# A change to a kernel

A Trainium2 kernel in raw Bass. Each change is traced through the code before it is run; then its result is given, and at the end why.

## The inputs

From the reference program:

~~~python
kernel_name = 'mk_perceiver_d1_seqx_r2_0e7c76'
~~~

The reference program's inputs, by name, type and shape:

~~~text
x: float32 [8, 128, 512]
ctx_1024: float32 [8, 2048, 512]
L0_xattn_wq: float32 [512, 512]
L0_xattn_wk: float32 [512, 512]
L0_xattn_wv: float32 [512, 512]
L0_xattn_wo: float32 [512, 512]
L0_xattn_rel_bias: float32 [32, 16]
L0_attn_ln1_w: float32 [512]
L0_attn_ln2_w: float32 [512]
L0_attn_Wq: float32 [512, 512]
L0_attn_Wk: float32 [512, 512]
L0_attn_Wv: float32 [512, 512]
L0_attn_Wg: float32 [512, 512]
L0_attn_Wo: float32 [512, 512]
L0_attn_gamma: float32 [16]
L0_attn_gn_w: float32 [512]
L0_attn_gn_b: float32 [512]
L0_attn_gate_w: float32 [1408, 512]
L0_attn_up_w: float32 [1408, 512]
L0_attn_down_w: float32 [512, 1408]
L0_ffn_w_router: float32 [512, 8]
L0_ffn_b_router: float32 [8]
L0_ffn_w1: float32 [8, 512, 2048]
L0_ffn_b1: float32 [8, 2048]
L0_ffn_w2: float32 [8, 2048, 512]
L0_ffn_b2: float32 [8, 512]
~~~

## The kernel

This version passes the check below. Parts that the changes do not touch are left out, as marked.

~~~python
from contextlib import ExitStack
import concourse.bass as bass
from concourse import mybir
F32 = mybir.dt.float32
F32R = mybir.dt.float32r
I32 = mybir.dt.int32
U32 = mybir.dt.uint32
ALU = mybir.AluOpType
ACT = mybir.ActivationFunctionType
AX = mybir.AxisListType
P = 128
B, T, D = 8, 128, 512
# ... lines 13 to 18 left out
C = SRC // CS
# ... lines 20 to 24 left out
E = 8
F = 2048
FT = F // P
Q = FT // 4
MT = B * T // P + E
RING_BANKS = 5
# ... lines 31 to 51 left out
def ring_plan():
    place, user, last, count = {}, {}, {}, 0
    for t in range(STEPS):
# ... lines 55 to 57 left out
        for kind, n in turn:
            if 0 <= n < LAST_T:
                for j in range(HG):
                    at = count % RING_BANKS
                    place[kind, HG * n + j] = at
                    user[kind, HG * n + j] = last.get(at, ("none", 0))
                    last[at] = (kind, HG * n + j)
# ... lines 65 to 73 left out
def attention_phase(nc, env):
    bank = env["bank"]
    ring, misc, kv_bank, o_bank = bank[0:RING_BANKS], bank[5], bank[6], bank[7]
    ident = env["ident"]
    with ExitStack() as ctx:
        def sb(name, shape, dt=F32):
            return ctx.enter_context(nc.sbuf_tensor(name, shape, dt))
        def sem(name):
            return ctx.enter_context(nc.semaphore(name))
        w_hi, w_lo, h_hi, h_lo = env["w_hi"], env["w_lo"], env["h_hi"], env["h_lo"]
        x_res, z, ln1 = env["x_res"], env["z"], env["ln1_sb"]
        r_mv, r_small, r_eps = env["r_mv"], env["r_small"], env["r_eps"]
        wkv_hi, wkv_lo = [w[:].rearrange("p s c n -> p (s c) n") for w in (w_hi, w_lo)]
        ctx_hi, ctx_lo = [h[:].rearrange("p c b t -> p (c b t)").rearrange("p (u c s) -> p u c s", u=2, c=DC)
                          for h in (h_hi, h_lo)]
# ... lines 89 to 92 left out
        bias = x_res[:, 0:4].rearrange("p b d -> p (b d)").rearrange("p (u j w) -> p u j w", u=2, j=HG)
        shift0 = x_res[:, 4:8].rearrange("p b d -> p (b d)").rearrange("p (u j s t) -> p u j s t", u=2, j=HG, s=2)
# ... lines 95 to 117 left out
        normed, turned, copied = sem("normed"), sem("turned"), sem("copied")
# ... lines 119 to 143 left out
        with nc.Block() as block:
            @block.sync
            def _(sp):
# ... lines 147 to 168 left out
                def load_shift0(i):
                    if i < 2:
                        sp.wait_ge(q_mm, B)
                    else:
                        last = (i - 2) // G * C * G + (i - 2) % G
                        sp.wait_ge(shifted, HG * (last + 1))
# ... lines 175 to 184 left out
                sp.dma_start(ident[:], env["ident_in"][:]).then_inc(ident_in, 16)
# ... lines 186 to 197 left out
                for t in range(STEPS):
# ... lines 199 to 222 left out
                    if t == BIAS_FREE:
                        sp.wait_ge(biased, HG * G * B)
                        sp.wait_ge(x_stored, 16 * (1 + B // 2))
                        sp.dma_start(x_res[:, 0:B // 2], env["x_dram"].rearrange("b t d -> t b d")[:, 0:B // 2]
# ... lines 227 to 230 left out
                    if t == SHIFT0_FREE:
                        sp.wait_ge(shifted, HG * (LAST_U + G))
                        sp.wait_ge(x_stored, 16 * B)
                        sp.dma_start(x_res[:, B // 2:B - 1], env["x_dram"].rearrange("b t d -> t b d")[:, B // 2:B - 1]
                                     ).then_inc(res_in[1], 16)
            @block.gpsimd
            def _(pool):
                def low_part(n, i):
                    pool.wait_ge(ctx_hi_done, n * DC + i + 1)
                    pool.tensor_tensor(ctx_lo[:, n % 2, i, :], raw[:, i % 2] if n else ctx0[:, i],
                                       ctx_hi[:, n % 2, i, :].bitcast(F32), ALU.subtract).then_inc(ctx_lo_done, 1)
                def first_shift(i):
                    pool.wait_ge(shift0_in[i % 2], 16 * (i // 2 + 1))
                    pool.wait_ge(shift_out, i + 1)
                    for s in range(2):
                        pool.tensor_tensor(shift0[:, i % 2, :, s, :], shift0[:, i % 2, :, s, :], shift[:, i % G],
                                           ALU.add).then_inc(shift0_done, 1)
                def add_up(u):
# ... lines 249 to 252 left out
                    if c == 0:
                        if b:
                            pool.wait_ge(total_mm, (b - 1) * G + g + 1)
                        pool.tensor_tensor(total[:, g], parts[0], parts[1], ALU.add).then_inc(add_step, 1)
                        parts = parts[2:]
                    for i, part in enumerate(parts):
                        pool.wait_ge(add_step, adds_done(u) - len(parts) + i)
                        pool.tensor_tensor(total[:, g], total[:, g], part, ALU.add).then_inc(add_step, 1)
# ... lines 261 to 274 left out
            def _(act):
                def high_part(n, i):
# ... lines 277 to 282 left out
                    act.activation(ctx_hi[:, n % 2, i, :], raw[:, i % 2] if n else ctx0[:, i], ACT.Copy
                                   ).then_inc(ctx_hi_done, 1)
                def keep_k(t):
# ... lines 286 to 291 left out
                    act.activation(k[:, n % C, g, :], kv_bank[:], ACT.Copy).then_inc(kv_out, 1)
                def keep_v(t):
# ... lines 294 to 297 left out
                    act.activation(v[:, n % (C + 1), g, :], (o_bank if t < LAG else kv_bank)[:], ACT.Copy
# ... lines 299 to 303 left out
                def keep_query(b):
                    act.wait_ge(q_mm, b + 1)
                    act.activation(q_home[b], misc[:].rearrange("p (g t) -> p g t", g=G), ACT.Copy).then_inc(q_done, 1)
                def high_weights(i):
                    act.wait_ge(wv_in if i else wk_in, 16)
                    for c in range(i * DC, (i + 1) * DC):
                        act.activation(wkv_hi[:, c, :], w_raw[:, c, :], ACT.Copy).then_inc(w_hi_done, 1)
                def keep_shift(i):
# ... lines 312 to 315 left out
                    act.activation(shift[:, g], misc[:].rearrange("p (j t) -> p j t", j=HG), ACT.Copy
# ... lines 317 to 323 left out
                def high_h(b):
                    act.wait_ge(turned, B + b + 1)
                    for c in range(DC):
                        cp = act.activation(h_hi[:, c, b, :], ring[b % RING_BANKS][:, c * T:(c + 1) * T], ACT.Copy,
# ... lines 328 to 333 left out
                for t in range(STEPS):
# ... lines 335 to 351 left out
                    if 0 <= t - RK_STEP < DC:
                        act.wait_ge(rk_in, 16)
                        act.wait_ge(kv_mm, 2 * LAST_T)
                        act.activation(w_hi[:, 0, t - RK_STEP, :], rk_raw[:, t - RK_STEP, :], ACT.Copy
# ... lines 356 to 362 left out
            def _(dve):
                def shift_scores(u):
# ... lines 365 to 373 left out
                    for j in range(HG):
# ... lines 375 to 377 left out
                        if c == 0:
                            i0 = 2
                            dve.tensor_tensor(pT[:, u % 2, j, 0:2], sc[:, 0:2], shift0[:, g % 2, j], ALU.add)
                        dve.tensor_tensor(pT[:, u % 2, j, i0:], sc[:, i0:],
                                          shift[:, g, j].unsqueeze(1).broadcast_to([P, ST - i0, T]), ALU.add
                                          ).then_inc(shifted, 1)
                def maxima(a):
                    m, g = divmod(a, G)
                    b, c = divmod(m, C)
                    for j in range(HG):
# ... lines 388 to 390 left out
                        if c == 0:
# ... lines 392 to 394 left out
                            dve.tensor_tensor(sc[:, 0:BW], sc[:, 0:BW], bias[:, i % 2, j, :], ALU.add
# ... lines 396 to 408 left out
                def divide(b):
                    dve.wait_ge(o_mm, (b + 1) * C * G)
                    dve.wait_ge(rinv_done, (b + 1) * G)
                    dve.tensor_tensor(aT[:], o_bank[:].rearrange("p (g t) -> p g t", g=G), aT[:], ALU.mult
                                      ).then_inc(o_done, 1)
                def residual(b):
                    dve.wait_ge(wo_mm, b + 1)
                    dve.wait_ge(x_in, 16 * (b + 1))
                    dve.tensor_tensor(x_row[:] if b < B - 1 else x_res[:, b, :], misc[:], x_row[:], ALU.add
                                      ).then_inc(x_done, 1)
                def moment(b):
# ... lines 420 to 423 left out
                    dve.bn_stats(stats[:, b, :], x_res[:, b, :]).then_inc(moments, 1)
                    dve.wait_ge(moments, MOMENT_AT[b])
                    dve.bn_aggr(r_mv[:, b, :], stats[:, b, :]).then_inc(moments, 1)
                def scales(part, first):
# ... lines 428 to 431 left out
                    dve.tensor_tensor(r_small[:, 4, part], r_small[:, 1, part], r_small[:, 1, part], ALU.mult
                                      ).then_inc(moments, 1)
                    dve.wait_ge(moments, n + 2)
                    dve.tensor_tensor(r_small[:, 2, part], r_small[:, 4, part], r_mv[:, part, 1], ALU.mult
                                      ).then_inc(moments, 1)
                def scales_end(part, first):
# ... lines 438 to 441 left out
                    dve.tensor_tensor(r_small[:, 6, part], r_small[:, 1, part], r_small[:, 5, part], ALU.mult
                                      ).then_inc(moments, 1)
                    dve.wait_ge(moments, n + 5)
                def normalise(b):
                    dve.tensor_scalar(normal[:, b, :], x_res[:, b, :], r_mv[:, b, 0:1], r_small[:, 6, b:b + 1],
                                      ALU.subtract, ALU.mult).then_inc(normed, 1)
                def low_h(b):
                    dve.wait_ge(h_hi_done, b + 1)
                    for c in range(DC):
                        lo = dve.scalar_tensor_tensor(out=h_lo[:, c, b, :], in0=ring[b % RING_BANKS][:, c * T:(c + 1) * T],
                                                      scalar=ln1[:, c:c + 1], in1=h_hi[:, c, b, :].bitcast(F32),
                                                      op0=ALU.mult, op1=ALU.subtract)
                    lo.then_inc(h_lo_done, 1)
                def low_weights(i):
                    for c in range(i * DC, (i + 1) * DC):
                        dve.wait_ge(w_hi_done, c + 1)
                        dve.tensor_tensor(wkv_lo[:, c, :], w_raw[:, c, :], wkv_hi[:, c, :].bitcast(F32), ALU.subtract
# ... lines 459 to 473 left out
                dve.tensor_scalar(table, misc[0:H, 0:BL], eps[0:H, 1:2], None, ALU.subtract).then_inc(table_done, 1)
# ... lines 475 to 477 left out
                for b in range(B):
                    dve.tensor_scalar(xs[:, b, :], xs[:, b, :], mv[:, b, 0:1], std[:, 1, b:b + 1], ALU.subtract, ALU.mult
                                      ).then_inc(normed, 1)
                for b in range(B):
                    dve.wait_ge(turned, b + 1)
                    dve.tensor_copy(xT[b // 4][:, b % 4], ring[b % RING_BANKS][:].rearrange("p (c t) -> p c t", c=DC)
                                    ).then_inc(copied, 1)
                for t in range(STEPS):
# ... lines 486 to 501 left out
                    if 0 <= t - RK_STEP - 1 < DC:
                        c = t - RK_STEP - 1
                        dve.wait_ge(w_hi_done, 2 * DC + c + 1)
                        dve.tensor_tensor(w_lo[:, 0, c, :], rk_raw[:, c, :], w_hi[:, 0, c, :].bitcast(F32), ALU.subtract
# ... lines 506 to 530 left out
            def _(pe):
# ... lines 532 to 559 left out
                def scores(a):
# ... lines 561 to 567 left out
                    if a == 0:
                        pe.wait_ge(copied, B)
# ... lines 570 to 612 left out
                def spread(i):
# ... lines 614 to 621 left out
                    for j in range(HG):
                        h = HG * g + j
                        mm = pe.transpose(misc[:, j * T:(j + 1) * T], mneg[:, h:h + 1].broadcast_to([P, P]), ident[:])
# ... lines 625 to 638 left out
                def turn_x():
                    pe.wait_ge(ident_in, 32)
                    for b in range(B):
                        pe.wait_ge(normed, b + 1)
                        if b >= RING_BANKS:
                            pe.wait_ge(copied, b - RING_BANKS + 1)
                        for c in range(DC):
                            mm = pe.transpose(ring[b % RING_BANKS][:, c * T:(c + 1) * T], xs[:, b, c * P:(c + 1) * P],
                                              ident[:])
                        mm.then_inc(turned, 1)
                def turn_h(b):
# ... lines 650 to 654 left out
                    for c in range(DC):
                        mm = pe.transpose(ring[b % RING_BANKS][:, c * T:(c + 1) * T], normal[:, b, c * P:(c + 1) * P],
                                          ident[:])
                    mm.then_inc(turned, 1)
                def query(b):
# ... lines 660 to 664 left out
                    pe.wait_ge(copied, b + 1)
# ... lines 666 to 710 left out
def retention_phase(nc, env):
    bank, ident, x_res, z = env["bank"], env["ident"], env["x_res"], env["z"]
# ... lines 713 to 715 left out
    SLOT = {name: i % 2 for i, (name, _) in enumerate(WEIGHTS)}
    NTH = {name: i for i, (name, _) in enumerate(WEIGHTS)}
    with ExitStack() as ctx:
        def sb(name, shape, dt=F32):
            return ctx.enter_context(nc.sbuf_tensor(name, shape, dt))
        def sem(name):
            return ctx.enter_context(nc.semaphore(name))
        h_hi, h_lo, w_hi, w_lo = env["h_hi"], env["h_lo"], env["w_hi"], env["w_lo"]
# ... lines 724 to 744 left out
        v_step = sem("r_v_step")
# ... lines 746 to 748 left out
        s_mm, p_done, y_mm, y_out = sem("r_s_mm"), sem("r_p_done"), sem("r_y_mm"), sem("r_y_out")
# ... lines 750 to 752 left out
        y_hi_done, y_lo_done = sem("r_y_hi"), sem("r_y_lo")
# ... lines 754 to 759 left out
        with nc.Block() as block:
            @block.sync
            def _(sp):
                for i, (name, src) in enumerate(WEIGHTS):
# ... lines 764 to 769 left out
            def _(pool):
                pool.dma_start(ahead[:], env["ahead_in"]).then_inc(c_in, 16)
                pool.dma_start(causal[:], env["causal_in"]).then_inc(c_in, 16)
                pool.dma_start(gam[:], env["gamma"].unsqueeze(0).broadcast_to([P, H])).then_inc(c_in, 16)
# ... lines 774 to 777 left out
            def _(act):
                def weights(name):
# ... lines 780 to 782 left out
                    for c in range(DC):
                        act.activation(w_hi[:, SLOT[name], c, :], w_raw[:, SLOT[name], c, :], ACT.Copy
                                       ).then_inc(w_hi_done, 1)
                weights("rq")
                act.wait_ge(v_step, 1)
# ... lines 788 to 790 left out
                act.wait_ge(v_step, 3)
# ... lines 792 to 795 left out
                for b in range(B):
# ... lines 797 to 802 left out
                    act.activation(yT[:, :, b, :], bank[6 + b % 2][:].rearrange("p (g t) -> p g t", g=G), ACT.Copy
                                   ).then_inc(y_out, 1)
# ... lines 805 to 810 left out
                for b in range(B):
                    act.wait_ge(gated, b + 1)
                    act.activation(h_hi[:, :, b, :], yT[:, :, b, :], ACT.Copy).then_inc(y_hi_done, 1)
# ... lines 814 to 820 left out
            def _(dve):
                count = [0]
                def step(ins):
                    count[0] += 1
                    ins.then_inc(v_step, 1)
                    dve.wait_ge(v_step, count[0])
                def weights(name):
                    for c in range(DC):
                        dve.wait_ge(w_hi_done, (NTH[name] - 1) * DC + c + 1)
                        dve.tensor_tensor(w_lo[:, SLOT[name], c, :], w_raw[:, SLOT[name], c, :],
                                          w_hi[:, SLOT[name], c, :].bitcast(F32), ALU.subtract).then_inc(w_lo_done, 1)
# ... lines 832 to 840 left out
                def decays():
                    dve.wait_ge(c_in, 96)
                    dve.tensor_scalar(gtmp[:, 0, :], gam[:], 0.0, None, ALU.min)
                    step(dve.scalar_tensor_tensor(out=gtmp[:, 1, :], in0=gam[:], scalar=-1.0, in1=gam[:], op0=ALU.mult,
                                                  op1=ALU.max))
                    dve.wait_ge(a_step, 2)
                    step(dve.tensor_tensor(gtmp[:, 1, :], gtmp[:, 0, :], gtmp[:, 3, :], ALU.subtract))
                    for h in range(H):
                        st = dve.tensor_scalar(decay[:, h, :], ahead[:], gtmp[:, 1, h:h + 1], None, ALU.mult)
                    step(st)
                for n, job in enumerate(jobs):
# ... lines 852 to 860 left out
                    if LAST_JOB["rk"] + 1 <= n < LAST_JOB["rk"] + 1 + B:
                        b = n - LAST_JOB["rk"] - 1
                        dve.tensor_scalar(z[:, b, :], x_res[:, b, :], mv[:, b, 0:1], small[:, 1, b:b + 1],
                                          ALU.subtract, ALU.mult)
                weights("ro")
                dve.wait_ge(a_step, 3)
                step(dve.tensor_tensor(decay[:], decay[:], causal[:].unsqueeze(1).broadcast_to([P, H, T]),
                                       ALU.mult))
                def weigh(b):
# ... lines 870 to 872 left out
                    for j in range(HG):
                        dve.tensor_tensor(pT[:, b % 2, j], bank[j][:].rearrange("p (g t) -> p g t", g=G),
                                          decay_of[:, j], ALU.mult).then_inc(p_done, 1)
                def pair_stats(b):
                    dve.wait_ge(y_out, b + 1)
# ... lines 878 to 891 left out
                step(dve.tensor_tensor(rows[:, 0, :], pmv[:, :, 0], bank[0][:, 0:G * B], ALU.subtract))
                step(dve.tensor_tensor(rows[:, 1, :], rows[:, 0, :], rows[:, 0, :], ALU.mult))
                step(dve.tensor_tensor(rows[:, 6, :], rows[:, 1, :], pmv[:, :, 1], ALU.add))
                moment = count[0]
                dve.wait_ge(a_step, 4)
                step(dve.reciprocal(rows[:, 3, :], rows[:, 2, :]))
                step(dve.tensor_tensor(rows[:, 4, :].rearrange("p (b g) -> p b g", g=G),
                                       rows[:, 3, :].rearrange("p (b g) -> p b g", g=G),
                                       gnw[:].unsqueeze(1).broadcast_to([P, B, G]), ALU.mult))
                step(dve.tensor_tensor(rows[:, 0, :], rows[:, 4, :], bank[0][:, 0:G * B], ALU.mult))
                step(dve.tensor_tensor(rows[:, 5, :].rearrange("p (b g) -> p b g", g=G),
                                       gnb[:].unsqueeze(1).broadcast_to([P, B, G]),
                                       rows[:, 0, :].rearrange("p (b g) -> p b g", g=G), ALU.subtract))
                assert moment == MOMENT, moment
                dve.wait_ge(gate_done, B)
                def gate(b):
                    for g in range(G):
                        m = b * G + g
                        sc = dve.tensor_scalar(yT[:, g, b, :], yT[:, g, b, :], rows[:, 4, m:m + 1],
                                               rows[:, 5, m:m + 1], ALU.mult, ALU.add)
                    sc.then_inc(scaled, 1)
                    dve.wait_ge(scaled, b + 1)
                    dve.tensor_tensor(yT[:, :, b, :], yT[:, :, b, :], gT[:, :, b, :], ALU.mult).then_inc(gated, 1)
                def gate_lo(b):
                    dve.wait_ge(y_hi_done, b + 1)
                    dve.tensor_tensor(h_lo[:, :, b, :], yT[:, :, b, :], h_hi[:, :, b, :].bitcast(F32), ALU.subtract
                                      ).then_inc(y_lo_done, 1)
                def keep(b):
                    dve.wait_ge(o_mm, b + 1)
                    dve.tensor_tensor(z[:, b, :], bank[2 + b % 2][:], z[:, b, :], ALU.add).then_inc(o_out, 1)
                    dve.wait_ge(o_out, b + 1)
                    dve.tensor_tensor(x_res[:, b, :], x_res[:, b, :], z[:, b, :], ALU.add)
# ... lines 924 to 932 left out
            def _(pe):
                def project(n, name, g, f):
# ... lines 935 to 941 left out
                    for i, (hs, ws) in enumerate(((h_hi, w_hi), (h_hi, w_lo), (h_lo, w_hi))):
# ... lines 943 to 959 left out
                def mix(b):
                    pe.wait_ge(p_done, (b + 1) * HG)
                    if b >= 2:
                        pe.wait_ge(y_out, b - 1)
# ... lines 964 to 969 left out
                for n, job in enumerate(jobs):
# ... lines 971 to 978 left out
                pe.wait_ge(v_step, MOMENT)
                pe.matmul(bank[1][:, 0:G * B], blk[:], rows[:, 6, :], start=True, stop=True).then_inc(var_mm, 1)
                for b in range(B):
                    pe.wait_ge(y_lo_done, b + 1)
                    if b >= 2:
                        pe.wait_ge(o_out, b - 1)
                    for i, (ys, ws) in enumerate(((h_hi, w_hi), (h_hi, w_lo), (h_lo, w_hi))):
# ... lines 986 to 989 left out
def glu_phase(nc, env):
    bank, ident, x_res, z = env["bank"], env["ident"], env["x_res"], env["z"]
# ... lines 992 to 996 left out
    with ExitStack() as ctx:
        def sb(name, shape, dt=F32):
            return ctx.enter_context(nc.sbuf_tensor(name, shape, dt))
        def sem(name):
            return ctx.enter_context(nc.semaphore(name))
# ... lines 1002 to 1033 left out
        normed, flipped, copied, logit_mm = sem("f_normed"), sem("f_turned"), sem("f_copied"), sem("f_logit_mm")
        with nc.Block() as block:
            @block.sync
            def _(sp):
                sp.dma_start(ln2[:], env["ln2"]).then_inc(ln2_in, 16)
                sp.dma_start(wr[:], env["w_router"].rearrange("(c p) e -> p c e", p=P)).then_inc(ln2_in, 16)
                for k, (i0, i1) in enumerate(PIECES):
                    for j, name in enumerate(("gate", "up")):
# ... lines 1042 to 1053 left out
                for n, at, size in ROUTE_INPUTS:
                    rows = env[n] if n == "before_in" else env[n].unsqueeze(0).broadcast_to([P, size])
                    sp.dma_start(arena[:, at:at + size], rows).then_inc(env["route_in"], 16)
# ... lines 1057 to 1063 left out
            def _(act):
                def weights(n):
                    i = n % IT
                    if n < IT:
                        for k, piece in enumerate(PIECES):
# ... lines 1069 to 1072 left out
                    for j in range(2):
                        cp = act.activation(gu_hi[:, n % 2, j], raw[:, j, :, i * P:(i + 1) * P], ACT.Copy)
                    cp.then_inc(gu_hi_done, 1)
                def tokens(half):
# ... lines 1077 to 1079 left out
                    for b in range(half * HALF, (half + 1) * HALF):
                        act.wait_ge(turned, b + 1)
                        for c in range(DC):
                            cp = act.activation(hT_hi[:, c, b % HALF * T:(b % HALF + 1) * T],
                                                bank[b % 2][:, c * T:(c + 1) * T], ACT.Copy, scale=ln2[:, c:c + 1])
# ... lines 1085 to 1088 left out
                for half in range(2):
# ... lines 1090 to 1094 left out
                    for i in range(IT):
# ... lines 1096 to 1104 left out
                        if half == 0:
                            act.wait_ge(down_in[i % RING], (i // RING + 1) * 16)
                            act.activation(down_hi[:, i, :], down[:, i % RING, :], ACT.Copy).then_inc(down_hi_done, 1)
                        act.wait_ge(prod_done, n + 1)
                        act.activation(aT_hi[:, i, :], prod[:, n % 2, :], ACT.Copy).then_inc(a_hi_done, 1)
# ... lines 1110 to 1112 left out
            def _(dve):
# ... lines 1114 to 1116 left out
                for b in range(B):
                    dve.tensor_scalar(z[:, b, :], z[:, b, :], scale[:, b:b + 1], None, ALU.mult).then_inc(scaled, 1)
                def weights(n):
                    i = n % IT
                    dve.wait_ge(gu_hi_done, n + 1)
                    for j in range(2):
                        sub = dve.tensor_tensor(gu_lo[:, n % 2, j], raw[:, j, :, i * P:(i + 1) * P],
                                                gu_hi[:, n % 2, j].bitcast(F32), ALU.subtract)
                    sub.then_inc(gu_lo_done, 1)
                def tokens(b):
                    dve.wait_ge(h_hi_done, b + 1)
                    for c in range(DC):
                        cols = slice(b % HALF * T, (b % HALF + 1) * T)
                        sub = dve.scalar_tensor_tensor(out=hT_lo[:, c, cols], in0=bank[b % 2][:, c * T:(c + 1) * T],
                                                       scalar=ln2[:, c:c + 1], in1=hT_hi[:, c, cols].bitcast(F32),
                                                       op0=ALU.mult, op1=ALU.subtract)
                    sub.then_inc(h_lo_done, 1)
                def narrowed(b):
                    dve.wait_ge(down_mm, b + 1)
                    dve.tensor_tensor(x_res[:, b, :], bank[6 + b % 2][:], x_res[:, b, :], ALU.add).then_inc(down_out, 1)
                def moment(b):
                    dve.wait_ge(down_out, b + 1)
                    dve.bn_stats(stats[:, b, :], x_res[:, b, :]).then_inc(moment_step, 1)
# ... lines 1140 to 1146 left out
                def normal(b):
                    dve.tensor_scalar(z[:, b, :], x_res[:, b, :], mv[:, b, 0:1], small[:, 1, b:b + 1],
                                      ALU.subtract, ALU.mult).then_inc(normed, 1)
                def keep_turned(b):
# ... lines 1151 to 1153 left out
                    dve.tensor_copy(xnT, bank[0][:].rearrange("p (c t) -> p c t", c=DC)).then_inc(copied, 1)
                for half in range(2):
# ... lines 1156 to 1167 left out
                    for i in range(IT):
# ... lines 1169 to 1181 left out
                        if half == 0:
                            dve.wait_ge(down_hi_done, i + 1)
                            dve.tensor_tensor(down_lo[:, i, :], down[:, i % RING, :], down_hi[:, i, :].bitcast(F32),
                                              ALU.subtract).then_inc(down_lo_done, 1)
                        dve.wait_ge(silu_done, n + 1)
                        dve.tensor_tensor(prod[:, n % 2, :], bank[4 + n % 2][:], prod[:, n % 2, :], ALU.mult
                                          ).then_inc(prod_done, 1)
                        dve.wait_ge(a_hi_done, n + 1)
                        dve.tensor_tensor(aT_lo[:, i, :], prod[:, n % 2, :], aT_hi[:, i, :].bitcast(F32),
                                          ALU.subtract).then_inc(a_lo_done, 1)
# ... lines 1192 to 1198 left out
            def _(pe):
                def turn(b):
# ... lines 1201 to 1203 left out
                    for c in range(DC):
                        mm = pe.transpose(bank[b % 2][:, c * T:(c + 1) * T], z[:, b, c * P:(c + 1) * P], ident[:])
                    mm.then_inc(turned, 1)
                def narrow(b):
# ... lines 1208 to 1210 left out
                    for i in range(IT):
# ... lines 1212 to 1218 left out
                        for k, (a, w) in enumerate(((aT_hi, down_hi[:]), (aT_lo, down_hi[:]), (aT_hi, down_lo[:]))):
# ... lines 1220 to 1222 left out
                def flip(b):
                    pe.wait_ge(normed, b + 1)
                    if b:
                        pe.wait_ge(copied, b)
                    for c in range(DC):
                        mm = pe.transpose(bank[0][:, c * T:(c + 1) * T], z[:, b, c * P:(c + 1) * P], ident[:])
                    mm.then_inc(flipped, 1)
                def logits(b):
                    pe.wait_ge(copied, b + 1)
# ... lines 1232 to 1239 left out
                for half in range(2):
                    pe.wait_ge(h_lo_done, (half + 1) * HALF)
                    for i in range(IT):
# ... lines 1243 to 1246 left out
                        for j in range(2):
                            for k, (w, h) in enumerate(((gu_hi, hT_hi), (gu_lo, hT_hi), (gu_hi, hT_lo))):
# ... lines 1249 to 1270 left out
ROUTE_INPUTS = (("before_in", 4096, P), ("iota_in", 4224, P), ("b_router", 4480, E), ("index_in", 4488, E),
# ... lines 1272 to 1283 left out
def load_b2(sp, env, e, s):
    sp.dma_start(env["b2_sb"][:, s, :], env["b2"][bass.ds(e, 1), :].broadcast_to([P, D])).then_inc(env["b2_in"][s], 16)
def expert_phase(nc, env):
    bank, ident, x_res = env["bank"], env["ident"], env["x_res"]
# ... lines 1288 to 1291 left out
    with ExitStack() as ctx:
        def sb(name, shape, dt=F32):
            return ctx.enter_context(nc.sbuf_tensor(name, shape, dt))
        def sem(name):
            return ctx.enter_context(nc.semaphore(name))
# ... lines 1297 to 1301 left out
        h_hi = sb("hslotT_hi", [P, FT, P], F32R)
        h_lo = sb("hslotT_lo", [P, FT, P], F32R)
        y = sb("y", [P, D])
        def part(at, size):
            return arena[:, at:at + size]
        def by_token(at):
            return part(at, B * E).rearrange("p (b e) -> p b e", b=B)
        before, iota, br, index, starts, tiles, lower = [part(at, size) for _, at, size in ROUTE_INPUTS]
        lower = lower.rearrange("p (e f) -> p e f", e=E)
        ones = part(4352, P)
        spot = part(4608, B * P).rearrange("p (b t) -> p b t", b=B)
        logit, hit, mine, pos = [by_token(5632 + i * B * E) for i in range(4)]
        top, first, slot_f, count, ntile, base, upto = [part(5888 + i * E, E) for i in range(7)]
        over = part(5952, E * E).rearrange("p (e f) -> p e f", e=E)
# ... lines 1316 to 1333 stand in the diff
            @block.sync
            def _(sp):
                def load_second(k, s, e):
                    for q in range(Q):
                        sp.wait_ge(w2_lo_done, k * Q - Q + q + 1)
                        load_w2(sp, env, e, q)
                    load_b2(sp, env, e, s)
                def rows(k):
                    sp.dma_start(xs[:], env["xs_dram"][bass.ds(k * P, P), :]).then_inc(xs_in, 16)
# ... lines 1343 to 1348 stand in the diff
                load_b2(sp, env, 0, 0)
                sp.wait_ge(x_out, 16 * B)
                rows(1)
                sp.wait_ge(v_step, ROUTED)
                sp.wait_ge(turned, 1)
                e = expert_of(sp, env, 1)
                load_w1(sp, env, e, 1)
                load_b1(sp, env, e, 1)
                load_second(1, 1, e)
                last = last_pair(sp)
                with sp.Fori(1, last + 1) as i:
                    for s in range(2):
                        k = i * 2 + s
                        e = expert_of(sp, env, k)
                        sp.wait_ge(up_mm, k * Q - Q)
                        load_w1(sp, env, e, s)
                        sp.wait_ge(down_mm, k - 1)
                        load_b1(sp, env, e, s)
                        rows(k)
                        store(k - 2, s, y_out[s])
                        load_second(k, s, e)
# ... lines 1370 to 1376 stand in the diff
                sp.wait_ge(stored, 16 * B)
            @block.gpsimd
            def _(pool):
                pool.memset(ones, 1.0).then_inc(ones_set, 1)
                pool.wait_ge(v_step, SLOTS)
                for b in range(B):
# ... lines 1383 to 1393 stand in the diff
                    for q in range(Q):
                        if q == 0 and (not isinstance(k, int) or k):
                            act.wait_ge(down_mm, k)
                        act.wait_ge(w2_in[q], k * 16 + 16)
                        for j in range(4 * q, 4 * q + 4):
                            cp = act.activation(w2_hi[:, j, :], w2[:, j, :], ACT.Copy)
                        cp.then_inc(w2_hi_done, 1)
                        if q == 0:
                            act.wait_ge(w1_in[s], (i + 1) * 32)
                        act.wait_ge(up_mm, k * Q + q + 1)
                        if not (isinstance(k, int) and k == 0 and q < 2):
                            act.wait_ge(h_lo_done, k * Q + q - 1)
                        for j in range(4 * q, 4 * q + 4):
                            ge = act.activation(h[:, q % 2, j % 4, :], bank[1 + q][:, j % 4 * P:(j % 4 + 1) * P],
                                                ACT.Gelu, bias=b1[:, s, j:j + 1])
                        ge.then_inc(gelu_done, 1)
                        act.wait_ge(gelu_done, k * Q + q + 1)
# ... lines 1411 to 1419 stand in the diff
                def step(ins):
                    steps[0] += 1
                    ins.then_inc(v_step, 1)
                    dve.wait_ge(v_step, steps[0])
                def all_tokens(row):
                    return row.unsqueeze(1).broadcast_to([P, B, E])
                def route():
                    dve.wait_ge(env["route_in"], 16 * len(ROUTE_INPUTS))
                    step(dve.tensor_tensor(logit, bank[1][:, 0:B * E].rearrange("p (b e) -> p b e", b=B), all_tokens(br),
                                           ALU.add))
                    step(dve.tensor_reduce(top, logit, AX.X, ALU.max))
                    step(dve.tensor_tensor(hit, logit, top.unsqueeze(2).broadcast_to([P, B, E]), ALU.is_lt))
                    step(dve.scalar_tensor_tensor(out=hit, in0=hit, scalar=float(E), in1=all_tokens(index), op0=ALU.mult,
                                                  op1=ALU.add))
                    step(dve.tensor_reduce(first, hit, AX.X, ALU.min))
                    step(dve.tensor_tensor(mine, all_tokens(index), first.unsqueeze(2).broadcast_to([P, B, E]),
                                           ALU.is_equal))
                    assert steps[0] == MINE
                    dve.wait_ge(rank_mm, 1)
                    step(dve.tensor_copy(count, bank[3][:, 0:E]))
                    step(dve.tensor_tensor(over, count.unsqueeze(2).broadcast_to([P, E, E]),
                                           starts.unsqueeze(1).broadcast_to([P, E, E]), ALU.is_gt))
                    step(dve.tensor_reduce(ntile, over, AX.X, ALU.add))
                    step(dve.tensor_scalar(ntile[:, 0:1], ntile[:, 0:1], 1.0, None, ALU.max))
                    step(dve.tensor_tensor(over, lower, ntile.unsqueeze(1).broadcast_to([P, E, E]), ALU.mult))
                    step(dve.tensor_reduce(base, over, AX.X, ALU.add))
                    dve.wait_ge(rank_mm, 2)
                    step(dve.tensor_tensor(pos, bank[2][:, 0:B * E].rearrange("p (b e) -> p b e", b=B),
                                           all_tokens(base), ALU.add))
                    step(dve.tensor_tensor(pos, pos, mine, ALU.mult))
                    step(dve.tensor_reduce(slot_f, pos, AX.X, ALU.add))
                    for b in range(B):
                        dve.tensor_scalar(spot[:, b, :], iota, slot_f[:, b:b + 1], None, ALU.is_equal
                                          ).then_inc(spot_done, 1)
                        if b == 0:
                            step(dve.tensor_copy(slot_u[:], slot_f))
                    step(dve.scalar_tensor_tensor(out=upto, in0=ntile, scalar=float(P), in1=base, op0=ALU.mult, op1=ALU.add))
                    assert steps[0] == SLOTS, steps
                    step(dve.tensor_scalar(te[:, 0:1], upto[:, E - 1:E], 1.0 / P, 1.0, ALU.mult, ALU.subtract))
                    step(dve.tensor_copy(last_tile[:], te[:, 0:1]))
                    step(dve.tensor_scalar(env["last_pair"][:], last_tile[:], 1, None, ALU.logical_shift_right))
                    step(dve.tensor_tensor(past, tiles.unsqueeze(2).broadcast_to([P, MT, E]),
                                           upto.unsqueeze(1).broadcast_to([P, MT, E]), ALU.is_ge))
# ... lines 1463 to 1468 stand in the diff
                    dve.tensor_copy(xT[:], bank[0][:].rearrange("p (c t) -> p c t", c=DC)).then_inc(copied, 1)
                def tile(k):
                    for q in range(Q):
                        fours = slice(4 * q, 4 * q + 4)
                        dve.wait_ge(w2_hi_done, k * Q + q + 1)
                        for j in range(4 * q, 4 * q + 4):
                            sub = dve.tensor_tensor(w2_lo[:, j, :], w2[:, j, :], w2_hi[:, j, :].bitcast(F32),
                                                    ALU.subtract)
                        sub.then_inc(w2_lo_done, 1)
                        dve.wait_ge(h_hi_done, k * Q + q + 1)
                        dve.tensor_tensor(h_lo[:, fours, :], h[:, q % 2], h_hi[:, fours, :].bitcast(F32),
                                          ALU.subtract).then_inc(h_lo_done, 1)
                def finish(k, s, i):
                    dve.wait_ge(down_mm, k + 1)
                    dve.wait_ge(b2_in[s], (i + 1) * 16)
                    if not isinstance(k, int) or k:
                        dve.wait_ge(y_out[1 - s], (i + s) * 16)
                    dve.tensor_tensor(y[:], bank[5 + s][:], b2[:, s, :], ALU.add).then_inc(y_done, 1)
                route()
                turn(0)
                for s in range(2):
# ... lines 1490 to 1503 stand in the diff
                    pe.wait_ge(xs_in, k * 16)
                    pe.wait_ge(copied, k)
                    for c in range(DC):
                        mm = pe.transpose(bank[0][:, c * P:(c + 1) * P], xs[:, c * P:(c + 1) * P], ident[:])
                    mm.then_inc(turned, 1)
                def widen(k, s, i):
                    pe.wait_ge(copied, k + 1)
                    pe.wait_ge(w1_in[s], (i + 1) * 32)
# ... lines 1512 to 1519 left out
                def narrow(k, s):
                    if not isinstance(k, int) or k > 1:
                        pe.wait_ge(y_done, k - 1)
                    for j in range(FT):
# ... lines 1524 to 1526 left out
                        for n, (a, w) in enumerate(((h_hi, w2_hi), (h_lo, w2_hi), (h_hi, w2_lo))):
# ... lines 1528 to 1534 left out
                def ranks():
                    pe.wait_ge(ones_set, 1)
                    pe.wait_ge(v_step, MINE)
# ... lines 1538 to 1541 left out
                    for b in range(B - 1):
                        mm = pe.matmul(bank[2][:, (b + 1) * E:B * E], ones,
                                       mine[:, b, :].unsqueeze(1).broadcast_to([P, B - 1 - b, E]), start=False,
                                       stop=(b == B - 2))
                    mm.then_inc(rank_mm, 1)
                def pick_first():
                    for c in range(DC):
                        for b in range(B):
                            if c == 0:
                                pe.wait_ge(spot_done, b + 1)
                            mm = pe.matmul(bank[0][:, c * P:(c + 1) * P], xn[:, b, c * P:(c + 1) * P], spot[:, b, :],
                                           start=(b == 0), stop=(b == B - 1))
                    mm.then_inc(turned, 1)
                ranks()
# ... lines 1556 to 1564 stand in the diff
    env["table_dram"] = nc.dram_tensor("bias_table", [H, BL], F32).ap()
    env["q_dram"] = nc.dram_tensor("q_scratch", [B, P, G, T], F32).ap()
    env["x_dram"] = nc.dram_tensor("x_scratch", [B, T, D], F32).ap()
    env["xs_dram"] = nc.dram_tensor("slots", [(MT + 1) * P, D], F32).ap()
    env["ctxT"] = ins["ctxT"].rearrange("b (c p) s -> b p c s", p=P)
    with ExitStack() as ctx:
        env["bank"] = [ctx.enter_context(nc.psum_tensor(f"bank{i}", [P, 512], F32)) for i in range(8)]
        env["ident"] = ctx.enter_context(nc.sbuf_tensor("ident", [P, P], F32))
        env["x_res"] = ctx.enter_context(nc.sbuf_tensor("x_res", [P, B, D], F32))
# ... lines 1574 to 1577 left out
        env["route_in"] = ctx.enter_context(nc.semaphore("f_route_in"))
        for name, n in (("w1_in", 2), ("w2_in", Q), ("b2_in", 2)):
            env[name] = [ctx.enter_context(nc.semaphore(f"e_{name}{i}")) for i in range(n)]
        with ExitStack() as layer:
            env["z_rms"] = layer.enter_context(nc.sbuf_tensor("z_rms", [P, 2, B], F32))
            with ExitStack() as shared:
                for name in ("w_hi", "w_lo"):
                    env[name] = shared.enter_context(nc.sbuf_tensor(name, [P, 2, DC, D], F32R))
                for name in ("h_hi", "h_lo"):
# ... lines 1587 to 1594 left out
        env["last_pair"] = ctx.enter_context(nc.sbuf_tensor("last_pair", [P, 1], I32))
# ... lines 1596 to 1598 left out
def bucket_of(rel):
    import math
    import numpy as np
    half, exact, far = NB // 2, NB // 4, 128
    dist = np.maximum(np.abs(rel), 1).astype(np.float32)
    steps = np.log(dist / np.float32(exact)) / np.float32(math.log(far / exact)) * np.float32(half - exact)
    large = np.minimum(exact + steps.astype(np.int32), half - 1)
    return (rel > 0) * half + np.where(np.abs(rel) < exact, np.abs(rel), large)
def constants():
    import numpy as np
    head = np.arange(P) // DH
    return {
        "ident_in": np.eye(P, dtype=np.float32),
        "onehot_in": (bucket_of(BL - T - np.arange(BL))[None, :] == np.arange(NB)[:, None]).astype(np.float32),
        "blk_in": (head[:, None] == head[None, :]).astype(np.float32) / np.float32(DH),
        "ahead_in": np.maximum(np.arange(T)[None, :] - np.arange(T)[:, None], 0).astype(np.float32),
        "causal_in": (np.arange(T)[None, :] >= np.arange(T)[:, None]).astype(np.float32),
        "before_in": (np.arange(T)[:, None] < np.arange(T)[None, :]).astype(np.float32),
        "index_in": np.arange(E, dtype=np.float32),
# ... lines 1618 to 1623 stand in the diff
    import numpy as np
    import concourse.bacc as bacc
    from concourse.bass_utils import run_bass_kernel_spmd
    arrays = {
        "x": inputs["x"],
        "ctxT": np.concatenate([inputs["ctx_1024"][:, BW - 1::-1], inputs["ctx_1024"][:, BW:]], axis=1).transpose(0, 2, 1),
        "wq": inputs["L0_xattn_wq"], "wk": inputs["L0_xattn_wk"],
        "wv": inputs["L0_xattn_wv"], "wo": inputs["L0_xattn_wo"],
        "rel_bias": inputs["L0_xattn_rel_bias"],
# ... lines 1633 to 1636 left out
        "ln1": inputs["L0_attn_ln1_w"].reshape(DC, P).T, "ln2": inputs["L0_attn_ln2_w"].reshape(DC, P).T,
        "gn_w": inputs["L0_attn_gn_w"].reshape(G, P).T, "gn_b": inputs["L0_attn_gn_b"].reshape(G, P).T,
        "w_router": inputs["L0_ffn_w_router"], "b_router": inputs["L0_ffn_b_router"],
        "w1": inputs["L0_ffn_w1"], "b1": inputs["L0_ffn_b1"].reshape(E, FT, P).transpose(0, 2, 1),
# ... lines 1641 to 1643 left out
    arrays = {k: np.ascontiguousarray(v) for k, v in arrays.items()}
    nc = bacc.Bacc("TRN2", target_bir_lowering=False, num_devices=1)
    ins = {k: nc.dram_tensor(k, v.shape, mybir.dt.from_np(v.dtype), kind="ExternalInput").ap()
# ... lines 1647 to 1650 left out
~~~

## The check

Each version is built for the chip and then run in the instruction-level simulator with its race detector on. The run must end, and the outputs must be finite and agree with the reference within bounds. A version can fail by a data race, a semaphore race, a deadlock, NaN or inf, wrong values, a read of memory that it has not written, or a refusal by the build. The simulator fills memory that was never written with NaN and refuses most reads of bytes that still belong to an earlier tile.

## Change 1, to the kernel above

~~~diff
--- before.py
+++ after.py
@@ -1316,18 +1316,28 @@
         past = part(6016, MT * E).rearrange("p (m e) -> p m e", m=MT)
         te = part(6144, MT)
         last_tile = sb("last_tile", [P, 1], I32)
+        slot_k = sb("slot_k", [P, B], F32)
+        last_slot = sb("last_slot", [P, 2], F32)
+        early = sb("early", [P, B], F32)
+        own_row = sb("own_row", [P, 1], F32)
+        marker = sb("marker", [P, 1], F32)
+        found_at = h_hi[:, 0:B, :]
+        y_hi, y_lo = [h_lo[:, 4 * i:4 * i + 4, :].rearrange("p j t -> p (j t)") for i in range(2)]
+        out_bank = [1, 2, 3, 4, 5, 1, 2, 3]
         v_step, ones_set, rank_mm, spot_done, x_out = (sem("f_v_step"), sem("f_ones"), sem("f_rank_mm"),
                                                        sem("f_spot"), sem("f_x_out"))
-        MINE, SLOTS, ROUTED = 6, 17, 24
+        MINE, SLOTS, ROUTED = 6, 17, 29
         back = w1[0].rearrange("p c n -> p (c n)")[:, 0:B * D].rearrange("p (b d) -> p b d", b=B)
         xs_in = sem("e_xs_in")
         y_out = [sem(f"e_y_out{i}") for i in range(2)]
-        last_out = sem("e_last_out")
+        spread_mm, found, y_hi_done, y_lo_done, out_mm = (sem("e_spread_mm"), sem("e_found"), sem("e_y_hi"),
+                                                          sem("e_y_lo"), sem("e_out_mm"))
         w2_hi_done, w2_lo_done, h_hi_done, h_lo_done = sem("e_w2_hi"), sem("e_w2_lo"), sem("e_h_hi"), sem("e_h_lo")
         turned, copied, up_mm, gelu_done = sem("e_turned"), sem("e_copied"), sem("e_up_mm"), sem("e_gelu")
         down_mm, y_done = sem("e_down_mm"), sem("e_y_done")
         sum_done, stored = sem("e_sum"), sem("e_stored")
-        back_in = [sem(f"e_back_in{b}") for b in range(B)]
+        back_in = [sem(f"e_back_in{i}") for i in range(2)]
+        back_added, row_in = sem("e_back_added"), sem("e_row_in")
         def last_pair(engine):
             return engine.value_load(env["last_pair"][0:1, 0:1], min_val=B * T // P // 2 - 1, max_val=MT // 2 - 1)
         with nc.Block() as block:
@@ -1343,6 +1353,7 @@
                 def store(k, s, out):
                     sp.wait_ge(y_done, k + 1)
                     sp.dma_start(env["xs_dram"][bass.ds(k * P, P), :], y[:]).then_inc(out, 16)
+                sp.dma_start(own_row[:], env["own_row_in"]).then_inc(row_in, 16)
                 load_b1(sp, env, 0, 0)
                 for q in range(Q):
                     load_w2(sp, env, 0, q)
@@ -1370,7 +1381,8 @@
                 sp.wait_ge(down_mm, last * 2 + 1)
                 rows(last * 2 + 2)
                 store(last * 2, 0, y_out[0])
-                store(last * 2 + 1, 1, last_out)
+                sp.wait_ge(y_out[0], last * 16 + 16)
+                sp.dma_start(marker[:], env["own_row_in"]).then_inc(row_in, 16)
                 for b in range(B):
                     sp.wait_ge(sum_done, b + 1)
                     sp.dma_start(env["out"][b], x_res[:, b, :]).then_inc(stored, 16)
@@ -1383,11 +1395,18 @@
                     pool.indirect_dma_start(out=env["xs_dram"][:, :],
                                             out_offset=bass.IndirectOffsetOnAxis(ap=slot_u[:, b:b + 1], axis=0),
                                             in_=xn[:, b, :], in_offset=None).then_inc(x_out, 16)
-                pool.wait_ge(last_out, 16)
+                pool.wait_ge(v_step, ROUTED)
+                pool.wait_ge(row_in, 32)
                 for b in range(B):
                     pool.indirect_dma_start(out=back[:, b, :], out_offset=None, in_=env["xs_dram"][:, :],
                                             in_offset=bass.IndirectOffsetOnAxis(ap=slot_u[:, b:b + 1], axis=0)
-                                            ).then_inc(back_in[b], 16)
+                                            ).then_inc(back_in[b // (B // 2)], 16)
+                for b in range(B):
+                    pool.wait_ge(back_in[b // (B // 2)], 16 * (B // 2))
+                    pool.tensor_scalar(back[:, b, :], back[:, b, :], early[:, b:b + 1], None, ALU.mult
+                                       ).then_inc(back_added, 1)
+                    pool.wait_ge(back_added, 2 * b + 1)
+                    pool.tensor_tensor(x_res[:, b, :], x_res[:, b, :], back[:, b, :], ALU.add).then_inc(back_added, 1)
             @block.scalar
             def _(act):
                 def tile(k, s, i):
@@ -1411,9 +1430,12 @@
                         act.activation(h_hi[:, 4 * q:4 * q + 4, :], h[:, q % 2], ACT.Copy).then_inc(h_hi_done, 1)
                 tile(0, 0, 0)
                 tile(1, 1, 0)
-                with act.Fori(1, last_pair(act) + 1) as i:
+                last = last_pair(act)
+                with act.Fori(1, last + 1) as i:
                     for s in range(2):
                         tile(i * 2 + s, s, i)
+                act.wait_ge(y_done, last * 2 + 2)
+                act.activation(y_hi, y[:], ACT.Copy).then_inc(y_hi_done, 1)
             @block.vector
             def _(dve):
                 steps = [0]
@@ -1463,6 +1485,12 @@
                     step(dve.tensor_reduce(te, past, AX.X, ALU.add))
                     step(dve.tensor_scalar(te, te, float(E - 1), None, ALU.min))
                     step(dve.tensor_copy(tile_expert[:], te))
+                    step(dve.tensor_copy(slot_k[:], slot_f))
+                    step(dve.tensor_copy(last_slot[:, 0:1], env["last_pair"][:]))
+                    step(dve.tensor_scalar(last_slot[:, 0:1], last_slot[:, 0:1], 2.0 * P, float(P), ALU.mult, ALU.add))
+                    step(dve.tensor_scalar(early[:], slot_k[:], last_slot[:, 0:1], None, ALU.is_lt))
+                    dve.wait_ge(row_in, 16)
+                    step(dve.tensor_tensor(last_slot[:, 1:2], last_slot[:, 0:1], own_row[:], ALU.add))
                     assert steps[0] == ROUTED, steps
                 def turn(k):
                     dve.wait_ge(turned, k + 1)
@@ -1490,14 +1518,22 @@
                     tile(s)
                     turn(s + 1)
                     finish(s, s, 0)
-                with dve.Fori(1, last_pair(dve) + 1) as i:
+                last = last_pair(dve)
+                with dve.Fori(1, last + 1) as i:
                     for s in range(2):
                         tile(i * 2 + s)
                         turn(i * 2 + s + 1)
                         finish(i * 2 + s, s, i)
+                dve.wait_ge(spread_mm, 2)
+                for i, at in enumerate((7, 0)):
+                    dve.tensor_scalar(found_at[:, 4 * i:4 * i + 4, :], bank[at][:].rearrange("p (b t) -> p b t", b=4),
+                                      last_slot[:, 1:2], None, ALU.is_equal).then_inc(found, 1)
+                dve.wait_ge(y_hi_done, 1)
+                dve.tensor_tensor(y_lo, y[:], y_hi.bitcast(F32), ALU.subtract).then_inc(y_lo_done, 1)
                 for b in range(B):
-                    dve.wait_ge(back_in[b], 16)
-                    dve.tensor_tensor(x_res[:, b, :], x_res[:, b, :], back[:, b, :], ALU.add).then_inc(sum_done, 1)
+                    dve.wait_ge(out_mm, b + 1)
+                    dve.wait_ge(back_added, 2 * b + 2)
+                    dve.tensor_tensor(x_res[:, b, :], bank[out_bank[b]][:], x_res[:, b, :], ALU.add).then_inc(sum_done, 1)
             @block.tensor
             def _(pe):
                 def turn(k):
@@ -1556,9 +1592,24 @@
                 pick_first()
                 tile(0, 0, 0)
                 tile(1, 1, 0)
-                with pe.Fori(1, last_pair(pe) + 1) as i:
+                last = last_pair(pe)
+                with pe.Fori(1, last + 1) as i:
                     for s in range(2):
                         tile(i * 2 + s, s, i)
+                pe.wait_ge(copied, last * 2 + 3)
+                for i, at in enumerate((7, 0)):
+                    for b in range(4):
+                        mm = pe.transpose(bank[at][:, b * T:(b + 1) * T],
+                                          slot_k[:, 4 * i + b:4 * i + b + 1].broadcast_to([P, P]), ident[:])
+                    mm.then_inc(spread_mm, 1)
+                pe.wait_ge(y_lo_done, 1)
+                for b in range(B):
+                    pe.wait_ge(found, b // 4 + 1)
+                    if b >= 5:
+                        pe.wait_ge(sum_done, b - 4)
+                    for i, part_of in enumerate((y_hi, y_lo)):
+                        mm = pe.matmul(bank[out_bank[b]][:], found_at[:, b, :], part_of, start=(i == 0), stop=(i == 1))
+                    mm.then_inc(out_mm, 1)
 def build(nc, ins, out):
     env = dict(ins)
     env["out"] = out
@@ -1618,6 +1669,7 @@
         "starts_in": np.arange(E, dtype=np.float32) * P,
         "tiles_in": np.arange(MT, dtype=np.float32) * P,
         "iota_in": np.arange(P, dtype=np.float32),
+        "own_row_in": np.arange(P, dtype=np.float32).reshape(P, 1),
         "lower_in": ((np.arange(E)[None, :] < np.arange(E)[:, None]) * P).astype(np.float32).reshape(-1),
     }
 def kernel(**inputs):
~~~

### Trace

1. The hunks in order.
- Setup: new SBUF `slot_k`, `last_slot`, `early`, `own_row`, `marker`. `found_at` aliases `h_hi[:, 0:8]`, `y_hi`/`y_lo` alias `h_lo[:, 0:4]` and `h_lo[:, 4:8]`, and `out_bank` uses banks 1 to 5. `ROUTED` goes 24 to 29. `last_out` goes, `back_in` shrinks from 8 to 2, and seven semaphores arrive.
- Sync: an `own_row` load at the start. At the end, the store of the last tile goes, and a wait on `y_out[0]` plus a `marker` load come.
- Pool: new waits before the gathers, then `back *= early` and `x_res += back`.
- Scalar: the register `last` is kept, and `y_hi` is copied from `y`.
- Vector routing: five more steps.
- Vector tail: builds `found_at` and `y_lo`, then adds the bank to `x_res`.
- Tensor tail: eight transposes into banks 7 and 0, then sixteen matmuls.
- Constants: `own_row_in`, [128, 1].

2. Step count. The new steps are `slot_k` 25, the copy of `last_pair` 26, its scaling 27, `early` 28 and the sum with `own_row` 29. The assertion against 29 holds. The sync queue waits for 29 before `load_w1(..., 1)`, but it issued the `own_row` load first, so `dve.wait_ge(row_in, 16)` cannot block it. Each step waits for its own increment, so the in-place scaling and the pointer scalar `last_slot[:, 0:1]` read finished data. `slot_f` is read at step 25, before the loads that sync holds behind `ROUTED`.

3. Values. For last = 3, `last_slot[:, 0]` = 3*256+128 = 896 = 7*128, the first slot of tile 7, which is `last*2+1`. Column 1 is 896+p. `early` is 1 for slots below 896. No token has a slot beyond that tile, because `last_pair` is the last tile shifted right by one. These integers are exact in fp32.

4. Could `row_in` be met by the wrong load? The `marker` load follows `sp.wait_ge(y_out[0], last * 16 + 16)`, which needs `y_done` from `finish(last*2)`, which is after the vector wait for 16. So 16 can come only from `own_row`. Pool waits for the full 32. The pair is ordered.

5. Are all stores to `xs_dram` complete before the gathers? With last = 3, `y_out[0]` covers tiles 0, 2, 4, 6: 64 = 3*16+16. `y_out[1]` covers tiles 1, 3, 5: 48. `finish(6)` waits for `y_out[1]` at (3+0)*16 = 48 before its `y_done`, and store 6 follows that. The `marker` load follows both, and `x_out` was waited for at 128 earlier in the same sync queue. `rows(8)` only reads. No write to `xs_dram` is open when Pool gathers.

6. `back` is `w1[0]`, and the gathers now start while tile 7 may still run. Tile 7 has s = 1 and its load goes to `w1[1]`. Tile 6 reads `w1[0]`; Pool's chain is `y_out[0]` from store 6, `y_done` 7, `down_mm` 7. Widen 6 must precede narrow 6, and the last load of `w1[0]` was for k = 6. The overlap is free.

7. Pool additions. Each `back_in[i]` receives four DMAs and the wait is 16*4 = 64, the full total, so no partial count is used. For b = 0 the multiply raises `back_added` to 1, the wait is 1, and the add raises it to 2. For b = 7 they are 15 and 16. Vector waits for 2b+2 before touching `x_res[:, b]`. The operands are all SBUF and fp32. The skill page on GPSIMD asks for a completion wait when one instruction reads what another core wrote; here the waits at 2b+1 stand even for the same partitions.

8. Gathered rows for tokens with `early` = 0 hold their own scattered `xn` row, since tile 7 is never stored back. That is finite, times 0.

9. Aliases on `h_hi` and `h_lo`. Vector writes `found_at` after `finish(7)` waited for `down_mm` 8, so all narrow matmuls have read both tensors. Scalar writes `y_hi` after `act.wait_ge(y_done, last * 2 + 2)` = 8, which also follows `down_mm` 8. Vector writes `y_lo` after `y_hi_done`. Its read of `y` is safe too, because `y_hi_done` implies that `y_done` for the last `y` was raised. Shapes: 8*128 columns for `found_at`, 4*128 = 512 for each part.

10. Banks. PE writes banks 7 and 0 after `copied` reaches 9; the vector `turn(8)` raises it to 9, so bank 0 has been read. Printed expert code uses banks 0, 1 to 4 and 5+s, leaving 7 idle. The output matmuls wait for `y_lo_done`, which follows the gelu reads of banks 1 to 4 and the read of bank 5 in `finish(6)`. For b = 5, 6, 7 on banks 1, 2, 3 the waits are `sum_done` 1, 2, 3, exactly the vector reads of b = 0, 1, 2. Vector reads of banks 7 and 0 never meet writes to banks 1 to 5. Each bank holds one group of two matmuls, start then stop, so no open group is cleared.

11. Matmul meaning. Each transpose gives `bank[j, t]` = slot of token t in every partition j. Comparing with 896+p yields lhsT[p, t]. The product is the row `y[p]` picked for token t. `y_hi + y_lo` keeps the precision of a split fp32r pair, both operands fp32r. `found` is 1 for b < 4 and 2 for b >= 4, raised in that order.

12. Does the sum over all 128 rows pull in padding slots? Yes: 0 times `y[p]` is added for each empty slot in the last tile, where formerly such rows were never gathered. If those rows were NaN, the output would be NaN. `xs_dram` is filled in printed lines only by scatters and stores; whether left-out lines fill the padding is not visible. The version before the change already runs `rows(k)` on padded tiles, and its transpose `xs.T @ ident` plus gelu and matmuls consume them, under a check that rejects unwritten reads and NaN on the way. This points to finite padding, but does not print the writer. The doubt remains open.

13. Deadlock. Sync waits for `y_out[0]`, then `sum_done`. Vector needs `spread_mm` 2, after PE's `copied` 9, which is already raised before `finish(7)`. PE needs `y_lo_done`, from vector after Scalar's `y_hi`, from `y_done` 8. Pool depends on sync only. No cycle.

14. Resources. Semaphores: minus 1 and minus 6, plus 5 and plus 2, net 0. SBUF growth is 80 data bytes per partition; the total cannot be formed. Whether `arrays` takes in `own_row_in` is in left-out lines, but it joins the same dictionary as the other constants.

15. Weighing. Order, counts, banks and aliases close. The riskiest new access is the matmul over whole `y_hi`/`y_lo`, whose ordering closes with `pe.wait_ge(y_lo_done, 1)`; its padding rows are the one remaining danger, and would show as NaN. The forecast is a pass, with NaN as the main alternative.

Verdict before the run: it passes the check (chance of passing: 69 in 100).

### Result

The version passed the check. It also gave the right result on a Trainium2 chip.

## Why change 1 passed

A near version failed with a semaphore race:

~~~text
SemaphoreRace: DVE (I-20617) waits for semaphore $100 f_route_in >= 112, which can be met by SP (I-18382) (incremented it to 16), SP (I-18383) (incremented it to 32), SP (I-18384) (incremented it to 48), SP (I-18385) (incremented it to 64), SP (I-18386) (incremented it to 80), SP (I-18387) (incremented it to 96), SP (I-18388) (incremented it to 112) and also by SP (I-18383) (incremented it to 32), SP (I-18384) (incremented it to 48), SP (I-18385) (incremented it to 64), SP (I-18386) (incremented it to 80), SP (I-18387) (incremented it to 96), SP (I-18388) (incremented it to 112), SP (I-19977) (incremented it to 128): on hardware the wait may pass after either.
~~~

From that version to this one:

~~~diff
--- before.py
+++ after.py
@@ -1338,5 +1338,5 @@
         sum_done, stored = sem("e_sum"), sem("e_stored")
         back_in = [sem(f"e_back_in{i}") for i in range(2)]
-        back_added, rows_stored = sem("e_back_added"), sem("e_rows_stored")
+        back_added, row_in = sem("e_back_added"), sem("e_row_in")
         def last_pair(engine):
             return engine.value_load(env["last_pair"][0:1, 0:1], min_val=B * T // P // 2 - 1, max_val=MT // 2 - 1)
@@ -1354,5 +1354,5 @@
                     sp.wait_ge(y_done, k + 1)
                     sp.dma_start(env["xs_dram"][bass.ds(k * P, P), :], y[:]).then_inc(out, 16)
-                sp.dma_start(own_row[:], env["own_row_in"]).then_inc(env["route_in"], 16)
+                sp.dma_start(own_row[:], env["own_row_in"]).then_inc(row_in, 16)
                 load_b1(sp, env, 0, 0)
                 for q in range(Q):
@@ -1383,5 +1383,5 @@
                 store(last * 2, 0, y_out[0])
                 sp.wait_ge(y_out[0], last * 16 + 16)
-                sp.dma_start(marker[:], env["own_row_in"]).then_inc(rows_stored, 16)
+                sp.dma_start(marker[:], env["own_row_in"]).then_inc(row_in, 16)
                 for b in range(B):
                     sp.wait_ge(sum_done, b + 1)
@@ -1397,5 +1397,5 @@
                                             in_=xn[:, b, :], in_offset=None).then_inc(x_out, 16)
                 pool.wait_ge(v_step, ROUTED)
-                pool.wait_ge(rows_stored, 16)
+                pool.wait_ge(row_in, 32)
                 for b in range(B):
                     pool.indirect_dma_start(out=back[:, b, :], out_offset=None, in_=env["xs_dram"][:, :],
@@ -1490,5 +1490,5 @@
                     step(dve.tensor_scalar(last_slot[:, 0:1], last_slot[:, 0:1], 2.0 * P, float(P), ALU.mult, ALU.add))
                     step(dve.tensor_scalar(early[:], slot_k[:], last_slot[:, 0:1], None, ALU.is_lt))
-                    dve.wait_ge(env["route_in"], 16 * len(ROUTE_INPUTS) + 16)
+                    dve.wait_ge(row_in, 16)
                     step(dve.tensor_tensor(last_slot[:, 1:2], last_slot[:, 0:1], own_row[:], ALU.add))
                     assert steps[0] == ROUTED, steps
~~~

The easiest place to break is the count on which the `own_row` load is announced. In this version it is `.then_inc(row_in, 16)`, and vector reads `own_row` only after `dve.wait_ge(row_in, 16)`. The `marker` load raises the same semaphore, but sync issues it after `sp.wait_ge(y_out[0], last * 16 + 16)`. That needs the store of tile `last * 2`, hence its `finish`, which vector runs after `route()`. So 16 can come only from `own_row`. Pool takes the full 32.

The near version put the load on `env["route_in"]`. The earlier wait in `route()`, `16 * len(ROUTE_INPUTS)`, is the 112 of the message, made by seven loads. The message's second set drops I-18382 and adds I-19977, which raises the count to 128; I-19977 is likely the `own_row` load. Nothing held it behind vector's wait or behind the seven counted increments, so 112 could be reached with a routing input still missing. The deciding rule is in the message, and the DMA page agrees: with DMAs in flight on one semaphore, a later one's increments can fill the count of an earlier one.

The early gathers also hold: the `marker` load follows the stores of tiles 0 to `last * 2`. The last tile reaches the output through the matmuls.

The trace in hindsight. The forecast was right. One line of step 13 is too narrow: Pool does not depend on sync only, since `pool.wait_ge(v_step, ROUTED)` waits on vector; vector raises that count in `route()`, where the added steps need only the `own_row` load from sync, so no cycle follows. Step 4 decided it: it asked whether `row_in` could be met by the wrong load and closed this with the `y_out[0]` wait, the point on which the near version differs. Recounted: `ROUTED` 29, `y_out[0]` 64 and `y_out[1]` 48 for last = 3, `copied` 9, semaphores minus 7 plus 7, and 80 bytes all stand. Step 12 rested on left-out lines for the padding rows; the pass settles that they are finite in the simulator run, and the chip gave the right result too. Step 14's doubts, the space total and whether `arrays` takes in `own_row_in`, are settled by the build and run.

To carry over. When a change adds a DMA load, check whether its semaphore already has a wait at a lower total such that neither the wait nor the increments it counts are ordered before the new load. Sharing is safe here only because the second load is issued after a chain that includes the first wait.
